# A change to a kernel

A Trainium2 kernel in raw Bass. Each change is traced through the code before it is run; then its result is given, and at the end why.

## The inputs

The reference program's inputs, by name, type and shape:

~~~text
x: float32 [6250, 256]
src: int32 [100000]
dst: int32 [100000]
L0_gnn_w0: float32 [256, 256]
L0_gnn_w1: float32 [256, 256]
L0_mix_Wq: float32 [256, 256]
L0_mix_Wkv: float32 [512, 256]
L0_mix_Wproj: float32 [256, 256]
L0_mix_bproj: float32 [256]
L0_ffn_W_gat: float32 [256, 16]
L0_ffn_att_src: float32 [4, 4]
L0_ffn_att_dst: float32 [4, 4]
L0_ffn_b_gat: float32 [16]
L0_ffn_ln_gamma: float32 [16]
L0_ffn_ln_beta: float32 [16]
L0_ffn_W1: float32 [4, 256, 512]
L0_ffn_b1: float32 [4, 512]
L0_ffn_W2: float32 [4, 512, 256]
L0_ffn_b2: float32 [4, 256]
L0_ffn_edge_index: int32 [2, 131072]
~~~

## The kernel

This version passes the check below. Parts that the changes do not touch are left out, as marked.

~~~python
# ... lines 1 to 8 stand in the diff
BANK = 512
N, D = 6250, 256
NB = -(-N // P)
TAIL = N - (NB - 1) * P
NPAD = NB * P
C = D // P
HEAD = 32
EPS = 1e-5
NE, F = 4, 512
FC = F // P
GH, GC = 4, 4
HW = GH * GC
ROW = HW + GH
# ... lines 22 to 39 stand in the diff
        self.tensor, self.words, self.at = tensor, words, 0
    def take(self, n, dtype=F32):
        words = n if dtype in (F32, I32) else -(-n // 2)
        a = self.at
        self.at += words
        assert self.at <= self.words, (self.at, self.words)
        ap = self.tensor[:, a:a + words]
        return ap if dtype is F32 else ap.bitcast(dtype)[:, 0:n]
class Steps:
    def __init__(self, eng, sem):
        self.eng, self.sem, self.base, self.k, self.turn = eng, sem, 0, 0, None
    def value(self):
        return self.base + self.k if self.turn is None else self.turn + (self.base + self.k)
    def did(self, ins):
        ins.then_inc(self.sem, 1)
        self.k += 1
    def settle(self):
        self.eng.wait_ge(self.sem, self.value())
    def do(self, ins):
        self.did(ins)
        self.settle()
    def enter(self, i, per_turn):
        self.base, self.k, self.turn = self.base + self.k, 0, i * per_turn
    def leave(self, turns, per_turn):
        assert self.k == per_turn, (self.k, per_turn)
        self.base, self.k, self.turn = self.base + turns * per_turn, 0, None
def layer(nc, io):
    ctx = ExitStack()
    with ctx:
        sem_names = []
        def sem(name):
            sem_names.append(name)
            return ctx.enter_context(nc.semaphore(name))
        def sb(name, cols, dtype=F32, rows=P):
            return ctx.enter_context(nc.sbuf_tensor(name, [rows, cols], dtype))
        msg_d = nc.dram_tensor("messages", (NPAD, D), F32, kind="Internal").ap()
        q_d = nc.dram_tensor("q_t", (P, C * NPAD), F32, kind="Internal").ap()
        xt_d = nc.dram_tensor("x2n_t", (P, C * NPAD), F32, kind="Internal").ap()
        row_d = nc.dram_tensor("gat_rows", (NPAD, ROW), F32, kind="Internal").ap()
# ... lines 79 to 93 stand in the diff
        w2 = ffn.take(NE * FC * D)
        xt3 = ffn.take(2 * C * P)
        hT = ffn.take(2 * F)
        outb = ffn.take(D)
# ... lines 98 to 110 stand in the diff
        ident = sb("ident", P)
        ident_b = sb("ident_b", P, BF16)
        ident_big = sb("ident_big", P, BF16)
        ones = sb("ones", P)
        ones16 = sb("ones16", 1, F16)
        before = sb("before", P)
        headmask = sb("headmask", P)
        cnt, off, til, cumt, base, totf = (sb(n, NB) for n in ("cnt", "off", "til", "cumt", "base", "totf"))
        tot = sb("tot", NB, I32)
# ... lines 120 to 141 stand in the diff
        xn2, xnT2 = ga.take(D), ga.take(D)
        hrow = ga.take(NB * ROW)
        ad_tmp = ga.take(NB * HW)
        dm = ga.take(NB * 2 * GH)
        rg = ga.take(G * ROW)
        st_gat = ga.take(G, I32)
# ... lines 148 to 176 stand in the diff
        kexp_ready, v_ready, k_ready, qexp_ready, q_ready = (sem(n) for n in (
            "kexp_ready", "v_ready", "k_ready", "qexp_ready", "q_ready"))
        msg_ready, msg_stored, msg_free, q_stored, q_free = (sem(n) for n in (
            "msg_ready", "msg_stored", "msg_free", "q_stored", "q_free"))
        ctx_used, ctx_done = sem("ctx_used"), sem("ctx_done")
        ctx_masked, cp_psum, cp_ready = sem("ctx_masked"), sem("cp_psum"), sem("cp_ready")
        q_back, den_psum, qn_ready, at_psum, at_added = (sem(n) for n in (
            "q_back", "den_psum", "qn_ready", "at_psum", "at_added"))
        conv_staged = sem("conv_staged")
        row_in = [sem(f"row_in{k}") for k in range(G)]
        conv_oh, conv_psum, conv_added = sem("conv_oh"), sem("conv_psum"), sem("conv_added")
        x2_ready = sem("x2_ready")
        xn2_ready, xt2_psum, xt2_ready, xt2_stored, xt2_free, h_psum = (sem(n) for n in (
# ... lines 190 to 203 left out
        def hold(eng, s, value):
            eng.wait_ge(s, value)
            eng.sem_inc(marks, 1)
        def columns(engine, row, at, n, most):
            return nc.values_load_multi_w_load_instructions(
                row[0:1, bass.ds(at, n)], engines=[engine], min_val=0, max_val=most,
                skip_runtime_bounds_check_because="they are columns of blocks, below the last block by construction")[1]
# ... lines 211 to 213 left out
        def _(sp):
            def load_edges(g):
                t, s = io["edges"][g]
                for dst, src in ((tg, t), (sr, s)):
                    sp.dma_start(dst[0:g.full, 0:g.T],
                                 src[0:g.full * g.T].rearrange("(p t) -> p t", t=g.T)).then_inc(edges_in[g], 16)
                    if g.rest:
                        sp.dma_start(dst[g.full:g.full + 1, 0:g.rest],
                                     src[g.full * g.T:g.E].rearrange("(p t) -> p t", t=g.rest)
                                     ).then_inc(edges_in[g], 16)
            sp.wait_ge(pads_set[CONV], 2)
# ... lines 225 to 228 left out
            sp.dma_start(x_sb[0:TAIL, (NB - 1) * D:], io["x"][(NB - 1) * P:N, :]).then_inc(x_in, 16)
# ... lines 230 to 233 left out
            for dst, src in ((w_kv, "WkvT"), (w_q, "WqT"), (w_p, "WprojT")):
                sp.dma_start(dst.rearrange("p (c n) -> p c n", c=C), io[src].rearrange(chunked, p=P)).then_inc(w_in, 16)
            sp.dma_start(bp_row[:], io["bproj"].rearrange("(a n) -> a n", a=1)).then_inc(w_in, 16)
            sp.dma_start(b1_col[:], io["b1T"]).then_inc(small_in, 16)
# ... lines 238 to 243 stand in the diff
                hold(sp, msg_ready, t + 2)
                sp.dma_start(msg_d[bass.ds(t * P, P), :], msgb).then_inc(msg_stored, 16)
                hold(sp, q_ready, t + 2)
                sp.dma_start(q_dv[:, :, bass.ds(t * P, P)], qq.rearrange("p (c n) -> p c n", c=C)).then_inc(q_stored, 16)
                hold(sp, msg_stored, t * 16 + 16)
                sp.sem_inc(msg_free, 1)
                hold(sp, q_stored, t * 16 + 16)
                sp.sem_inc(q_free, 1)
# ... lines 252 to 259 stand in the diff
            with sp.Fori(0, NB) as t:
                hold(sp, xt2_ready, t + 1)
                sp.dma_start(xt_dv[:, :, bass.ds(t * P, P)], xnT2.rearrange("p (c n) -> p c n", c=C)).then_inc(xt2_stored, 16)
                hold(sp, xt2_stored, t * 16 + 16)
                sp.sem_inc(xt2_free, 1)
            sp.wait_ge(hrow_ready, 1)
            sp.dma_start(row_d.rearrange("(t p) r -> p t r", p=P), hrow.rearrange("p (t r) -> p t r", r=ROW)).then_inc(hrow_stored, 16)
            sp.wait_ge(m_ready, GAT.NT // HALF)
            sp.dma_start(w1.rearrange("p (c n) -> p c n", c=C), io["W1"].rearrange(chunked, p=P)).then_inc(ffn_in, 16)
            sp.dma_start(w2.rearrange("p (c n) -> p c n", c=NE * FC), io["W2"].rearrange(chunked, p=P)).then_inc(ffn_in, 16)
# ... lines 270 to 272 left out
            sp.sem_inc(out_free, 1)
# ... lines 274 to 285 left out
        def _(pool):
            gp = nc.gpsimd
# ... lines 288 to 305 left out
            gp.tensor_scalar(ident_big[:], ident[:], BIG, None, ALU.mult).then_inc(const_ready, 1)
            for h in range(P // HEAD):
                pool.wait_ge(const_ready, 11 + h)
                gp.memset(headmask[h * HEAD:(h + 1) * HEAD, h * HEAD:(h + 1) * HEAD], 1.0).then_inc(const_ready, 1)
            pool.wait_ge(const_ready, 11 + P // HEAD)
            for g in (CONV, GAT):
                gp.memset(idx[g][:], 0).then_inc(const_ready, 1)
                gp.memset(dlo[g][:], -1.0).then_inc(const_ready, 1)
            def gather(g, table, width, dest, stage, staged, arrived):
                with pool.Fori(0, g.NT // G) as i:
                    for k in range(G):
                        if k % HALF == 0:
                            hold(pool, staged, i * 2 + (k // HALF + 1))
                        gp.indirect_dma_start(
# ... lines 320 to 325 stand in the diff
            gather(GAT, row_d, ROW, rg, st_gat, gat_staged, gat_in)
        @block.vector
        def _(dve):
# ... lines 329 to 411 stand in the diff
                for a, w in g.chunks:
                    do(V.tensor_scalar(tmp[:, 0:w], idx[g][:, a:a + w], 255, None, ALU.bitwise_and))
                    do(V.tensor_scalar(dlo[g][:, a:a + w], tmp[:, 0:w], -1.0, None, ALU.add))
# ... lines 415 to 421 stand in the diff
                st.leave(NB, 1)
                st.settle()
                me, mo, ve, vo = dve_s[:, :, 1], dve_s[:, :, 4], dve_s[:, :, 2], dve_s[:, :, 5]
# ... lines 425 to 431 left out
                V.tensor_tensor(var[:], st2[:], st1[:], ALU.add).then_inc(var_ready[n], 1)
                dve.wait_ge(std_ready[n], 1)
                do(V.reciprocal(rstd[:], st2[:]))
            def normalise(out, t):
# ... lines 436 to 464 stand in the diff
                do(V.tensor_scalar(ks[:, c * P:(c + 1) * P], headmask[:], ps[:, 6, 256 + c:257 + c], None, ALU.mult))
            V.memset(signal_word[:], 0.0).then_inc(ctx_masked, 1)
            dve.wait_ge(cp_psum, 1)
            V.tensor_copy(cpw[:, 0:D], ps[:, 3, 0:D]).then_inc(cp_ready, 1)
# ... lines 469 to 501 stand in the diff
                dve.wait_ge(xt2_psum, t + 1)
                normalise(xn2, t).then_inc(xn2_ready, 1)
            dve.wait_ge(h_psum, NB)
# ... lines 505 to 520 left out
            with dve.Fori(0, GAT.NT // G) as i:
                ats = columns(DVE, dm_at, i * G, G, dm_most)
                for k in range(G + 1):
# ... lines 524 to 527 left out
                    if k:
                        j = k - 1
                        m4 = mx[:, (j % 4) * GH:(j % 4 + 1) * GH]
                        dst = dm[:, bass.ds(ats[j] + GH, GH)]
# ... lines 532 to 548 left out
            def onehots(par, first):
# ... lines 550 to 605 left out
            do(V.memset(hrow[:, 0:NB * NE], 0.0))
            for e in range(NE):
                for j in range(NE):
# ... lines 609 to 615 stand in the diff
            do(V.reciprocal(st1[:], st1[:]))
            do(V.tensor_tensor(g3, g3, st1[:].rearrange("p (t a) -> p t a", a=1).broadcast_to((P, NB, NE)), ALU.mult))
            dve.sem_inc(y_taken, 2)
            with dve.Fori(0, NB) as t:
                hold(dve, out_free, t + 1)
                for e in range(NE):
                    dve.wait_ge(y_psum, t * NE + (e + 3))
                    if e:
                        dve.wait_ge(y_taken, t * NE + (e + 2))
                    V.scalar_tensor_tensor(outb, ps[:, 6 + e % 2, 0:D], gate[:, bass.ds(t * NE + e, 1)],
                                           outb if e else nodes(x_sb, t), ALU.mult, ALU.add).then_inc(y_taken, 1)
        @block.scalar
        def _(act):
            A = nc.scalar.activation
# ... lines 630 to 637 left out
            def take_block(t, last=False):
                act.wait_ge(kv_psum, t + 1)
                act.wait_ge(ctx_used, t + 1)
                A(kexp, ps[:, 5, 0:D], ACT.Exp).then_inc(kexp_ready, 1)
                A(vv, ps[:, 5, D:2 * D], ACT.Copy).then_inc(v_ready, 1)
# ... lines 643 to 645 left out
                A(msgb, ps[:, 4, D:2 * D], ACT.Copy).then_inc(msg_ready, 1)
                act.wait_ge(q_psum, t + 1)
                A(qexp, ps[:, 7, 0:D], ACT.Exp).then_inc(qexp_ready, 1)
                if not last:
                    take_xt(t + 2)
# ... lines 651 to 666 stand in the diff
                act.wait_ge(xt2_free, t + 1)
                A(xnT2, ps[:, 3, 0:D], ACT.Copy).then_inc(xt2_ready, 1)
            act.wait_ge(hrow_ready, 1)
# ... lines 670 to 673 left out
            with act.Fori(0, GAT.NT // G) as i:
                for h in range(2):
# ... lines 676 to 679 left out
                    act.wait_ge(max_psum, i * G + (h + 1) * HALF)
# ... lines 681 to 695 left out
            with act.Fori(0, NB) as t:
                for e in range(NE):
                    act.wait_ge(hid_psum, t * NE + (e + 1))
                    act.wait_ge(y_psum, t * NE + (e + 1))
                    for c in range(FC):
                        ins = A(hT[:, (e % 2) * F + c * P:(e % 2) * F + (c + 1) * P],
# ... lines 702 to 704 left out
        def _(pe):
            M = nc.tensor.matmul
            def transposed(src):
                for c in range(C):
                    ins = nc.tensor.transpose(ps[:, 3, c * P:(c + 1) * P], src[:, c * P:(c + 1) * P], ident[:])
                return ins
            def chunks(out, left, right):
                for c in range(C):
                    ins = M(out, left[c], right[c], start=(c == 0), stop=(c == C - 1))
                return ins
            def cut(ap, w):
                return [ap[:, c * w:(c + 1) * w] for c in range(C)]
# ... lines 717 to 748 stand in the diff
            pe.wait_ge(sorts[CONV]["block_known"], 1)
            M(ps[:, 6, :], zero16[:], iota_t[:, 0:BANK], start=True, stop=False, skip_group_check=True)
            pe.sem_inc(ctx_used, 1)
            pe.wait_ge(xn_ready, 1)
            transposed(xn).then_inc(xt_psum, 1)
            def project(t, rows_, last=False):
                pe.wait_ge(xt_ready, t + 1)
                chunks(ps[:, 5, :], cut(xnT, P), cut(w_kv, 512)).then_inc(kv_psum, 1)
                pe.wait_ge(msg_ready, t + 1)
                chunks(ps[:, 4, :], cut(xnT, P), cut(w_wk, 512)).then_inc(w_psum, 1)
                pe.wait_ge(q_ready, t + 1)
                for o in range(C):
                    ins = chunks(ps[:, 7, o * P:(o + 1) * P],
# ... lines 762 to 768 left out
                for c in range(C):
                    one = slice(c * P, (c + 1) * P)
                    M(ps[:, 6, c * P:(c + 1) * P], vv[0:rows_, one], kk[0:rows_, one], start=False, stop=last,
                      skip_group_check=True)
                    ins = M(ps[:, 6, 256 + c:257 + c], kk[0:rows_, one], ones[0:rows_, 0:1], start=False, stop=last,
                            skip_group_check=True)
                ins.then_inc(ctx_used, 1)
            pe.sem_inc(msg_ready, 1)
            pe.sem_inc(q_ready, 1)
            with pe.Fori(0, NB - 1) as t:
                project(t, P)
# ... lines 780 to 811 stand in the diff
            with pe.Fori(0, NB) as t:
                pe.wait_ge(xn2_ready, t + 1)
                transposed(xn2).then_inc(xt2_psum, 1)
                pe.wait_ge(xt2_ready, t + 1)
                out = flat[:, bass.ds(t * HW, HW)]
                chunks(out, cut(xnT2, P), cut(w_g, HW)).then_inc(h_psum, 1)
# ... lines 818 to 820 left out
            pe.sem_inc(max_psum, G)
            four = ident_big[:].rearrange("p (a n) -> p a n", a=1).broadcast_to((P, GH, P))
            with pe.Fori(0, GAT.NT // G) as i:
                for k in range(G):
                    bank = 4 + k % 4
# ... lines 826 to 830 left out
                    for h in range(GH):
                        s1 = sbf[:, k * GH + h:k * GH + h + 1].broadcast_to((P, P))
                        ins = M(ps[:, bank, h * P:(h + 1) * P], s1, ident_b[:], start=False, stop=(h == GH - 1))
# ... lines 834 to 836 left out
            def turn_onehots(b, par):
                pe.wait_ge(oh_ready, b * HALF + HALF)
                for k in range(HALF):
                    ins = nc.tensor.transpose(ps[:, 4 + k // 4, (k % 4) * P:(k % 4 + 1) * P],
                                              ohf[par][:, k * P:(k + 1) * P], ident[:])
                ins.then_inc(ohT_psum, 1)
            def fetch_targets(b):
                ats = columns(PE, dm_at, b * HALF, HALF, dm_most)
                pe.wait_ge(ohT_ready, b + 1)
                for k in range(HALF):
                    ins = M(ps[:, 6, k * 2 * GH:(k + 1) * 2 * GH], ohT[:, k * P:(k + 1) * P],
                            dm[:, bass.ds(ats[k], 2 * GH)], start=True, stop=True)
                ins.then_inc(dm_psum, 1)
            def sum_messages(b, par):
                ats = columns(PE, sum_at, b * HALF, HALF, sum_most)
                pe.wait_ge(m_ready, b + 1)
                for k in range(HALF):
                    ins = M(flat[:, bass.ds(ats[k], ROW)], ohf[par][:, k * P:(k + 1) * P],
# ... lines 855 to 872 left out
            def hidden(e, par):
                for f in range(FC):
                    at = e * F + f * P
# ... lines 876 to 932 left out
~~~

## The check

Each version is built for the chip and then run in the instruction-level simulator with its race detector on. The run must end, and the outputs must be finite and agree with the reference within bounds. A version can fail by a data race, a semaphore race, a deadlock, NaN or inf, wrong values, a read of memory that it has not written, or a refusal by the build. The simulator fills memory that was never written with NaN and refuses most reads of bytes that still belong to an earlier tile.

## Change 1, to the kernel above

~~~diff
--- before.py
+++ after.py
@@ -1,8 +1,8 @@
 from contextlib import ExitStack
 import concourse.bass as bass
 from concourse import mybir
-F32, I32, F16, BF16, U16 = (mybir.dt.float32, mybir.dt.int32, mybir.dt.float16, mybir.dt.bfloat16,
-                            mybir.dt.uint16)
+F32, I32, I16, F16, BF16, U16 = (mybir.dt.float32, mybir.dt.int32, mybir.dt.int16, mybir.dt.float16,
+                                 mybir.dt.bfloat16, mybir.dt.uint16)
 DVE, PE = mybir.EngineType.DVE, mybir.EngineType.PE
 ALU, ACT, AX = mybir.AluOpType, mybir.ActivationFunctionType, mybir.AxisListType
 P = 128
@@ -22,18 +22,22 @@
 G = 16
 BIG = 1e30
 HALF = 8
+RING = 4
 PER_BANK = 25
 class Graph:
-    def __init__(self, edges):
+    def __init__(self, edges, turns):
         self.E = edges
-        self.T = 2 * -(-edges // (2 * P))
+        self.turns = turns
+        self.per_turn = 2 * -(-edges // (2 * P * turns))
+        self.T = self.per_turn * turns
         most = (edges + NB * (P - 1)) // P
         self.NT = -(-most // G) * G
         self.chunks = [(a, min(BANK, self.NT - a)) for a in range(0, self.NT, BANK)]
         self.full = edges // self.T
         self.rest = edges - self.full * self.T
 CONSTS = 9 + 2 + P // HEAD + 4
-CONV, GAT = Graph(100000), Graph(131072)
+CONV = Graph(100000, NB)
+GAT = Graph(131072, CONV.NT // G)
 TM, NTM = max(CONV.T, GAT.T), max(CONV.NT, GAT.NT)
 class Carve:
     def __init__(self, tensor, words):
@@ -79,15 +83,20 @@
         q_dv = q_d.rearrange("p (c n) -> p c n", c=C)
         xt_dv = xt_d.rearrange("p (c n) -> p c n", c=C)
         x_sb = sb("x_sb", NB * D)
-        arena_words = max(NB * D + 9 * TM + NTM, GAT.NT * ROW)
+        sort_words = 3 * TM + TM // 2 + NTM + TM + (3 * (CONV.T + GAT.T)) // 2 + 2 * (CONV.T + GAT.T)
+        arena_words = max(NB * D + sort_words, GAT.NT * ROW)
         arena_t = sb("arena", arena_words)
         arena = Carve(arena_t, arena_words)
         acc = arena.take(NB * D)
         tg, sr, tmp = (arena.take(TM, I32) for _ in range(3))
-        bk, oh = arena.take(TM, F16), arena.take(TM, F16)
+        oh = arena.take(TM, F16)
         cum = arena.take(NTM)
-        pos, slo, shi = (arena.take(TM) for _ in range(3))
-        hi, lo = arena.take(TM), arena.take(TM)
+        pos = arena.take(TM)
+        bk = {g: arena.take(g.T, F16) for g in (CONV, GAT)}
+        slo = {g: arena.take(g.T, F16) for g in (CONV, GAT)}
+        shi = {g: arena.take(g.T, F16) for g in (CONV, GAT)}
+        hi = {g: arena.take(g.T) for g in (CONV, GAT)}
+        lo = {g: arena.take(g.T) for g in (CONV, GAT)}
         rows_all = arena_t[:, 0:GAT.NT * ROW]
         ffn = Carve(arena_t, arena_words)
         w1 = ffn.take(C * NE * F)
@@ -98,13 +107,14 @@
         b2_row = ffn.take(NE * D)[0:1, :]
         idx = {CONV: sb("conv_idx", CONV.NT + G, I32), GAT: sb("gat_idx", GAT.NT + G, I32)}
         dlo = {CONV: sb("conv_dlo", CONV.NT + G, F16), GAT: sb("gat_dlo", GAT.NT + G, F16)}
-        conv_at = sb("conv_at", CONV.NT, I32, 1)
-        dm_at = sb("dm_at", GAT.NT, I32, 1)
-        sum_at = sb("sum_at", GAT.NT, I32, 1)
+        conv_at = sb("conv_at", CONV.NT + 1, I16, 1)
+        dm_at = sb("dm_at", GAT.NT, I16, 1)
+        sum_at = sb("sum_at", GAT.NT, I16, 1)
         iota_t = sb("iota_t", NTM, F16)
-        slot1h = [sb(f"slot1h{k}", NTM, F16) for k in range(2)]
-        put_hi = [sb(f"put_hi{k}", P, F16) for k in range(2)]
-        put_lo = [sb(f"put_lo{k}", P, F16) for k in range(2)]
+        slot1h = [sb(f"slot1h{k}", NTM, F16) for k in range(RING)]
+        lo1h = [sb(f"lo1h{k}", P, F16) for k in range(RING)]
+        put_hi = [sb(f"put_hi{k}", P, F16) for k in range(RING)]
+        put_lo = [sb(f"put_lo{k}", P, F16) for k in range(RING)]
         iota_p = sb("iota_p", P, F16)
         iota_b = sb("iota_b", 64)
         zero16 = sb("zero16", P, F16)
@@ -120,22 +130,25 @@
         bcol = sb("bcol", 1)
         cmpb = slot1h[0]
         signal_word = sb("signal_word", 1)
-        stat = sb("stat", NB * 6)
+        stat = cum[:, 0:NB * 6]
         mean, var, rstd, st1, st2 = (sb(n, NB) for n in ("mean", "var", "rstd", "st1", "st2"))
-        shared_words = 7040
+        shared_words = 6416
         shared_t = sb("shared", shared_words)
         ph = Carve(shared_t, shared_words)
+        xn, kk, qexp = (ph.take(D) for _ in range(3))
+        ks = ph.take(C * P)
+        cpw = ph.take(C * D)
+        bp_row = ph.take(D)[0:1, :]
+        cv = Carve(shared_t, shared_words)
+        cv.at = ph.at
         w_wk = ph.take(C * 512)
         w_kv = ph.take(C * 512)
         w_q = ph.take(C * D)
         w_p = ph.take(C * D)
-        xn, xnT, kexp, kk, vv, qexp, qq, msgb = (ph.take(D) for _ in range(8))
-        ks, cbt = ph.take(C * P), ph.take(C * P)
-        cpw = ph.take(C * D)
-        bp_row = ph.take(D)[0:1, :]
-        cv = Carve(shared_t, shared_words)
+        xnT, kexp, vv, qq, msgb = (ph.take(D) for _ in range(5))
+        cbt = ph.take(C * P)
         rows = cv.take(G * D)
-        oh1 = [cv.take(P) for _ in range(2)]
+        oh1 = [cv.take(P) for _ in range(RING)]
         st_conv = cv.take(G, I32)
         ga = Carve(shared_t, shared_words)
         w_g = ga.take(C * HW)
@@ -148,29 +161,31 @@
         sbf = ga.take(G * GH, BF16)
         nohb = [ga.take(P, BF16) for _ in range(4)]
         mx = ga.take(4 * GH)
-        ohf = [ga.take(HALF * P) for _ in range(2)]
-        ohT = ga.take(HALF * P)
+        ga_one = Carve(arena_t, arena_words)
+        ga_one.at = GAT.NT * ROW
+        ohf = [ga_one.take(HALF * P) for _ in range(2)]
+        ohT = ga_one.take(HALF * P)
         zz, ee = ga.take(HALF * GH), ga.take(HALF * GH)
         msg = ga.take(HALF * ROW)
         den = ga.take(NB * GH)
         eself = ga.take(NB * GH)
         b1_col = sb("b1_col", NE * FC)
         smalls = sb("smalls", 5 * HW)
-        gate = sb("gate", NB * NE)
+        gate = ga.take(NB * NE)
         ps = ctx.enter_context(nc.psum_tensor("ps", [P, 8, BANK], F32))
         def nodes(ap, t, w=D):
             return ap[:, bass.ds(t * w, w)]
         const_ready = sem("const_ready")
         edges_in = {CONV: sem("conv_edges_in"), GAT: sem("gat_edges_in")}
-        pads_set = {CONV: sem("conv_pads_set")}
+        pads_set = {CONV: sem("conv_pads_set"), GAT: sem("gat_pads_set")}
         x_in, w_in, wg_in, ffn_in, small_in = (sem(n) for n in ("x_in", "w_in", "wg_in", "ffn_in", "small_in"))
         x_pad = sem("x_pad")
         dve_step, act_step, marks = sem("dve_step"), sem("act_step"), sem("marks")
         sorts = {}
         for g, nm in ((CONV, "conv"), (GAT, "gat")):
             sorts[g] = {k: sem(f"{nm}_{k}") for k in
-                        ("counted", "prefix", "based", "basecol", "compared", "blocks", "block_known",
-                         "onehots", "placed", "sorted")}
+                        ("unpacked", "counted", "prefix", "based", "basecol", "compared", "blocks",
+                         "block_known", "onehots", "puts", "placed", "sorted")}
         var_ready, std_ready = [sem("var1"), sem("var2")], [sem("std1"), sem("std2")]
         xn_ready, xt_psum, xt_ready = sem("xn_ready"), sem("xt_psum"), sem("xt_ready")
         kv_psum, w_psum, q_psum = sem("kv_psum"), sem("w_psum"), sem("q_psum")
@@ -238,6 +253,8 @@
             for k, name in enumerate(("att_src", "att_dst", "b_gat", "gamma", "beta")):
                 src = io[name].rearrange("(a n) -> a n", a=1).broadcast_to((P, HW))
                 sp.dma_start(smalls[:, k * HW:(k + 1) * HW], src).then_inc(small_in, 16)
+            sp.wait_ge(pads_set[GAT], 2)
+            load_edges(GAT)
             sp.sem_inc(msg_free, 1)
             sp.sem_inc(q_free, 1)
             with sp.Fori(0, NB) as t:
@@ -252,8 +269,7 @@
             with sp.Fori(0, NB) as t:
                 hold(sp, qn_ready, t + 1)
                 sp.dma_start(qexp.rearrange("p (c n) -> p c n", c=C), q_dv[:, :, bass.ds(t * P, P)]).then_inc(q_back, 16)
-            sp.wait_ge(sorts[CONV]["sorted"], 1)
-            load_edges(GAT)
+                hold(sp, q_back, t * 16 + 16)
             sp.wait_ge(x2_ready, 1)
             sp.dma_start(w_g.rearrange("p (c n) -> p c n", c=C), io["W_gat"].rearrange(chunked, p=P)).then_inc(wg_in, 16)
             sp.sem_inc(xt2_free, 1)
@@ -320,6 +336,9 @@
                             out=dest[:, k * width:(k + 1) * width], out_offset=None, in_=table,
                             in_offset=bass.IndirectOffsetOnAxis(ap=stage[:, k:k + 1], axis=0),
                         ).then_inc(arrived[k], 16)
+            pool.wait_ge(sorts[CONV]["unpacked"], 1)
+            gp.memset(tg[:], 8191).then_inc(pads_set[GAT], 1)
+            gp.memset(sr[:], 0).then_inc(pads_set[GAT], 1)
             pool.wait_ge(msg_stored, 16 * NB)
             gather(CONV, msg_d, D, rows, st_conv, conv_staged, row_in)
             pool.wait_ge(hrow_stored, 16)
@@ -329,83 +348,83 @@
             V = nc.vector
             st = Steps(dve, dve_step)
             do = st.do
-            def sort_prepare(g):
-                s, T, NT = sorts[g], g.T, g.NT
-                tg_, sr_, tmp_, bk_, oh_ = tg[:, 0:T], sr[:, 0:T], tmp[:, 0:T], bk[:, 0:T], oh[:, 0:T]
-                cum_, pos_, slo_, shi_, hi_, lo_ = (a[:, 0:T] for a in (cum, pos, slo, shi, hi, lo))
+            def unpack_edges(g):
+                s, T = sorts[g], g.T
+                tg_, sr_, tmp_, cum_ = (a[:, 0:T] for a in (tg, sr, tmp, cum))
                 dve.wait_ge(edges_in[g], 64 if g.rest else 32)
                 do(V.tensor_scalar(tmp_, tg_, 7, None, ALU.logical_shift_right))
-                do(V.tensor_copy(bk_, tmp_))
+                do(V.tensor_copy(bk[g], tmp_))
                 do(V.tensor_scalar(tg_, tg_, P - 1, None, ALU.bitwise_and))
-                do(V.tensor_scalar(lo_, tg_, 1.0, 1 / 2048, ALU.add, ALU.mult))
+                do(V.tensor_scalar(lo[g], tg_, 1.0, 1 / 2048, ALU.add, ALU.mult))
                 do(V.tensor_scalar(sr_, sr_, float(N - 1), None, ALU.min))
                 do(V.tensor_scalar(tmp_, sr_, 7, None, ALU.bitwise_and))
                 do(V.tensor_scalar(cum_, tmp_, 256 / 2048, None, ALU.mult))
-                do(V.tensor_tensor(lo_, lo_, cum_, ALU.add))
+                do(V.tensor_tensor(lo[g], lo[g], cum_, ALU.add))
                 do(V.tensor_scalar(tmp_, sr_, 3, None, ALU.logical_shift_right))
-                do(V.tensor_copy(hi_, tmp_))
-                do(V.memset(pos_, 0.0))
-                with dve.Fori(0, NB) as b:
-                    st.enter(b, 1)
-                    st.settle()
-                    st.did(V.tensor_scalar(oh_, bk_, iota_b[:, bass.ds(b, 1)], 0.0, ALU.is_equal, ALU.add,
-                                           accum_out=cnt[:, bass.ds(b, 1)]))
-                st.leave(NB, 1)
-                st.settle()
+                V.tensor_copy(hi[g], tmp_).then_inc(s["unpacked"], 1)
+            def count_block(g, b):
+                st.did(V.tensor_scalar(oh[:, 0:g.T], bk[g], iota_b[:, bass.ds(b, 1)], 0.0, ALU.is_equal, ALU.add,
+                                       accum_out=cnt[:, bass.ds(b, 1)]))
+            def block_offsets(g):
+                s = sorts[g]
                 V.tensor_copy(off[:], cnt[:]).then_inc(s["counted"], 1)
                 dve.wait_ge(s["prefix"], 1)
-                do(V.tensor_scalar(tot[:], ps[:, 6, 64:64 + NB], 127.0, None, ALU.add))
+                do(V.tensor_scalar(tot[:], ps[:, 2, 64:64 + NB], 127.0, None, ALU.add))
                 do(V.tensor_scalar(tot[:], tot[:], 7, None, ALU.logical_shift_right))
                 do(V.tensor_copy(til[:], tot[:]))
                 do(V.tensor_tensor_scan(cumt[:], til[:], til[:], 0.0, ALU.add, ALU.max))
                 do(V.tensor_tensor(base[:], cumt[:], til[:], ALU.subtract))
-                V.scalar_tensor_tensor(off[:], base[:], float(P), ps[:, 6, 0:NB], ALU.mult, ALU.add
+                V.scalar_tensor_tensor(off[:], base[:], float(P), ps[:, 2, 0:NB], ALU.mult, ALU.add
                                        ).then_inc(s["based"], 1)
                 dve.wait_ge(s["based"], 1)
-                with dve.Fori(0, NB) as b:
-                    st.enter(b, 3)
-                    st.settle()
-                    do(V.tensor_scalar(oh_, bk_, iota_b[:, bass.ds(b, 1)], None, ALU.is_equal))
-                    st.did(V.tensor_tensor_scan(cum_, oh_, oh_, off[:, bass.ds(b, 1)], ALU.add, ALU.max))
-                    hold(dve, dve_step, st.value())
-                    st.did(V.copy_predicated(pos_, oh_.bitcast(U16), cum_))
-                st.leave(NB, 3)
-                st.settle()
-                do(V.tensor_scalar(tmp_, pos_, -1.0, None, ALU.add))
-                do(V.tensor_scalar(tg_, tmp_, P - 1, None, ALU.bitwise_and))
-                do(V.tensor_copy(slo_, tg_))
-                do(V.tensor_scalar(tmp_, tmp_, 7, None, ALU.arith_shift_right))
-                do(V.tensor_copy(shi_, tmp_))
                 dve.wait_ge(s["basecol"], 1)
-                do(V.tensor_copy(bcol[0:NB, :], ps[0:NB, 6, 128:129]))
-                V.tensor_scalar(cmpb[0:NB, 0:NT], iota_t[0:NB, 0:NT], bcol[0:NB, :], None, ALU.is_ge
+                do(V.tensor_copy(bcol[0:NB, :], ps[0:NB, 2, 128:129]))
+                V.tensor_scalar(cmpb[0:NB, 0:g.NT], iota_t[0:NB, 0:g.NT], bcol[0:NB, :], None, ALU.is_ge
                                 ).then_inc(s["compared"], 1)
                 dve.wait_ge(s["blocks"], 1)
                 for q, (a, w) in enumerate(g.chunks):
-                    blk = ps[0:1, q, 0:w]
+                    blk = ps[0:1, 3 + q, 0:w]
                     if g is CONV:
-                        do(V.tensor_scalar(conv_at[:, a:a + w], blk, -1.0, float(D), ALU.add, ALU.mult))
+                        do(V.tensor_scalar(conv_at[:, a + 1:a + 1 + w], blk, -1.0, float(D), ALU.add, ALU.mult))
                     else:
                         do(V.tensor_scalar(dm_at[:, a:a + w], blk, -1.0, float(2 * GH), ALU.add, ALU.mult))
-                        do(V.tensor_scalar(sum_at[:, a:a + w], blk, float(PER_BANK), float(BANK - PER_BANK * ROW),
+                        do(V.tensor_scalar(cum[0:1, 0:w], blk, float(PER_BANK), float(BANK - PER_BANK * ROW),
                                            ALU.is_gt, ALU.mult))
-                        do(V.tensor_scalar(cum[0:1, 0:w], blk, -1.0, float(ROW), ALU.add, ALU.mult))
-                        do(V.tensor_tensor(sum_at[:, a:a + w], sum_at[:, a:a + w], cum[0:1, 0:w], ALU.add))
+                        do(V.tensor_scalar(tmp[0:1, 0:w], blk, -1.0, float(ROW), ALU.add, ALU.mult))
+                        do(V.tensor_tensor(sum_at[:, a:a + w], cum[0:1, 0:w], tmp[0:1, 0:w], ALU.add))
+                if g is CONV:
+                    do(V.memset(conv_at[:, 0:1], 0))
                 V.memset(signal_word[:], 0.0).then_inc(s["block_known"], 1)
-            def sort_place(g):
+                do(V.memset(pos[:], 0.0))
+            def slots_of_block(g, b):
+                oh_, cum_, pos_ = oh[:, 0:g.T], cum[:, 0:g.T], pos[:, 0:g.T]
+                st.did(V.tensor_scalar(oh_, bk[g], iota_b[:, bass.ds(b, 1)], None, ALU.is_equal))
+                yield
+                st.settle()
+                st.did(V.tensor_tensor_scan(cum_, oh_, oh_, off[:, bass.ds(b, 1)], ALU.add, ALU.max))
+                yield
+                hold(dve, dve_step, st.value())
+                st.did(V.copy_predicated(pos_, oh_.bitcast(U16), cum_))
+                yield
+            def split_slots(g):
+                T = g.T
+                st.settle()
+                do(V.tensor_scalar(tmp[:, 0:T], pos[:, 0:T], -1.0, None, ALU.add))
+                do(V.tensor_scalar(tg[:, 0:T], tmp[:, 0:T], P - 1, None, ALU.bitwise_and))
+                do(V.tensor_copy(slo[g], tg[:, 0:T]))
+                do(V.tensor_scalar(tmp[:, 0:T], tmp[:, 0:T], 7, None, ALU.arith_shift_right))
+                do(V.tensor_copy(shi[g], tmp[:, 0:T]))
+            def place_column(g, n, k):
                 s = sorts[g]
-                dve.wait_ge(s["block_known"], 1)
-                with dve.Fori(0, g.T // 2) as i:
-                    for k in range(2):
-                        col = bass.ds(i * 2 + k, 1)
-                        dve.wait_ge(s["placed"], i * 2 + (k + 1))
-                        V.tensor_scalar(slot1h[k][:, 0:g.NT], iota_t[:, 0:g.NT], shi[:, col], None,
-                                        ALU.is_equal).then_inc(s["onehots"], 1)
-                        V.tensor_scalar(put_hi[k][:], iota_p[:], slo[:, col], hi[:, col], ALU.is_equal,
-                                        ALU.mult).then_inc(s["onehots"], 1)
-                        V.tensor_scalar(put_lo[k][:], iota_p[:], slo[:, col], lo[:, col], ALU.is_equal,
-                                        ALU.mult).then_inc(s["onehots"], 1)
-                dve.wait_ge(s["placed"], g.T + 3)
+                col = bass.ds(n + k, 1)
+                dve.wait_ge(s["placed"], n + (k + 1))
+                V.tensor_scalar(slot1h[k % RING][:, 0:g.NT], iota_t[:, 0:g.NT], shi[g][:, col], None,
+                                ALU.is_equal).then_inc(s["onehots"], 1)
+                V.tensor_scalar(lo1h[k % RING][:], iota_p[:], slo[g][:, col], None, ALU.is_equal
+                                ).then_inc(s["onehots"], 1)
+            def take_sorted(g):
+                s = sorts[g]
+                dve.wait_ge(s["placed"], g.T + RING + 1)
                 for q, (a, w) in enumerate(g.chunks):
                     do(V.tensor_scalar(cum[:, a:a + w], ps[:, q, 0:w], 2048.0, None, ALU.mult))
                 do(V.tensor_copy(idx[g][:, 0:g.NT], cum[:, 0:g.NT]))
@@ -415,7 +434,7 @@
                 V.tensor_scalar(idx[g][:, 0:g.NT], idx[g][:, 0:g.NT], 8, None, ALU.logical_shift_right
                                 ).then_inc(s["sorted"], 1)
             def layernorm_stats(n):
-                dve_s = stat[:].rearrange("p (t s) -> p t s", s=6)
+                dve_s = stat.rearrange("p (t s) -> p t s", s=6)
                 with dve.Fori(0, NB) as t:
                     st.enter(t, 1)
                     st.did(V.bn_stats(stat[:, bass.ds(t * 6, 6)], nodes(x_sb, t)))
@@ -436,29 +455,43 @@
                 return V.tensor_scalar(out, nodes(x_sb, t), mean[:, bass.ds(t, 1)], rstd[:, bass.ds(t, 1)],
                                        ALU.subtract, ALU.mult)
             dve.wait_ge(const_ready, CONSTS)
-            sort_prepare(CONV)
+            unpack_edges(CONV)
+            with dve.Fori(0, NB) as b:
+                st.enter(b, 1)
+                st.settle()
+                count_block(CONV, b)
+            st.leave(NB, 1)
+            st.settle()
+            block_offsets(CONV)
             dve.wait_ge(x_in, 32)
             layernorm_stats(0)
+            unpack_edges(GAT)
+            dve.wait_ge(sorts[GAT]["unpacked"], 1)
             normalise(xn, 0).then_inc(xn_ready, 1)
             def elu_parts(t, last=False):
                 if not last:
                     dve.wait_ge(xt_psum, t + 1)
                     normalise(xn, t + 1).then_inc(xn_ready, 1)
+                for _ in slots_of_block(CONV, t):
+                    pass
+                st.settle()
                 dve.wait_ge(kexp_ready, t + 1)
                 do(V.tensor_scalar(kexp, kexp, 1.0, None, ALU.min))
                 dve.wait_ge(ctx_used, t + 1)
                 dve.wait_ge(v_ready, t + 1)
                 V.scalar_tensor_tensor(kk, ps[:, 5, 0:D], 0.0, kexp, ALU.max, ALU.add).then_inc(k_ready, 1)
+                count_block(GAT, t)
                 dve.wait_ge(qexp_ready, t + 1)
                 do(V.tensor_scalar(qexp, qexp, 1.0, None, ALU.min))
                 dve.wait_ge(q_free, t + 1)
                 V.scalar_tensor_tensor(qq, ps[:, 7, 0:D], 0.0, qexp, ALU.max, ALU.add).then_inc(q_ready, 1)
             with dve.Fori(0, NB - 1) as t:
-                st.enter(t, 2)
+                st.enter(t, 6)
                 elu_parts(t)
-            st.leave(NB - 1, 2)
+            st.leave(NB - 1, 6)
             elu_parts(NB - 1, last=True)
-            sort_place(CONV)
+            split_slots(CONV)
+            block_offsets(GAT)
             dve.wait_ge(ctx_done, 1)
             for c in range(C):
                 do(V.tensor_tensor(cbt[:, c * P:(c + 1) * P], ps[:, 6, c * P:(c + 1) * P], headmask[:], ALU.mult))
@@ -469,33 +502,60 @@
             V.tensor_copy(cpw[:, D:], ps[:, 7, 0:D]).then_inc(cp_ready, 1)
             dve.sem_inc(qn_ready, 1)
             with dve.Fori(0, NB) as t:
-                st.enter(t, 2)
-                dve.wait_ge(den_psum, t + 1)
-                do(V.tensor_scalar(xn, ps[:, 5, 0:D], 1e-6, None, ALU.max))
-                do(V.reciprocal(xn, xn))
-                dve.wait_ge(q_back, t * 16 + 16)
-                V.tensor_tensor(kk, qexp, xn, ALU.mult).then_inc(qn_ready, 1)
-                dve.wait_ge(at_psum, t + 1)
-                V.tensor_tensor(nodes(x_sb, t), nodes(x_sb, t), ps[:, 4, 0:D], ALU.add).then_inc(at_added, 1)
+                st.enter(t, 3)
+                slots = slots_of_block(GAT, t)
+                for k in range(CONV.per_turn):
+                    place_column(CONV, t * CONV.per_turn, k)
+                    if k in (1, 6, 11):
+                        next(slots)
+            st.leave(NB, 3)
+            take_sorted(CONV)
+            split_slots(GAT)
+            dve.wait_ge(msg_stored, 16 * NB)
+            dve.wait_ge(q_stored, 16 * NB)
+            dve.sem_inc(conv_added, RING - 1)
+            dve.sem_inc(at_added, 1)
+            def conv_onehot(i, k):
+                dve.wait_ge(conv_psum, i * G + (k + 1))
+                V.tensor_scalar(oh1[k % RING], iota_p[:], dlo[CONV][:, bass.ds(i * G + k, 1)], None,
+                                ALU.is_equal).then_inc(conv_oh, 1)
+            def conv_add(i, k, at):
+                dst = acc[:, bass.ds(at, D)]
+                dve.wait_ge(conv_psum, i * G + (k + 1 + RING))
+                dve.wait_ge(conv_added, i * G + (k + RING))
+                V.tensor_tensor(dst, dst, ps[:, 4 + k % RING, 0:D], ALU.add).then_inc(conv_added, 1)
+            def conv_turn(i, attention):
+                ats = columns(DVE, conv_at, i * G, G, (NB - 1) * D)
+                sorted_ = 0
+                for k in range(G):
+                    conv_onehot(i, k + 2)
+                    while sorted_ < GAT.per_turn * (k + 1) // G:
+                        place_column(GAT, i * GAT.per_turn, sorted_)
+                        sorted_ += 1
+                    conv_add(i, k - 1, ats[k])
+                    if attention and k == 6:
+                        dve.wait_ge(den_psum, i + 1)
+                        do(V.tensor_scalar(xn, ps[:, 3, 0:D], 1e-6, None, ALU.max))
+                        do(V.reciprocal(xn, xn))
+                        dve.wait_ge(q_back, i * 16 + 16)
+                        V.tensor_tensor(kk, qexp, xn, ALU.mult).then_inc(qn_ready, 1)
+                    if attention and k == 14:
+                        dve.wait_ge(at_psum, i + 1)
+                        V.tensor_tensor(nodes(x_sb, i), nodes(x_sb, i), ps[:, 3, 0:D], ALU.add).then_inc(at_added, 1)
+            conv_onehot(0, 0)
+            conv_onehot(0, 1)
+            with dve.Fori(0, NB) as i:
+                st.enter(i, 2)
+                conv_turn(i, True)
             st.leave(NB, 2)
-            dve.sem_inc(conv_added, 2)
-            with dve.Fori(0, CONV.NT // G) as i:
-                ats = columns(DVE, conv_at, i * G, G, (NB - 1) * D)
-                for k in range(G + 1):
-                    if k < G:
-                        dve.wait_ge(conv_psum, i * G + (k + 1))
-                        V.tensor_scalar(oh1[k % 2], iota_p[:], dlo[CONV][:, bass.ds(i * G + k, 1)], None,
-                                        ALU.is_equal).then_inc(conv_oh, 1)
-                    if k:
-                        j = k - 1
-                        dst = acc[:, bass.ds(ats[j], D)]
-                        dve.wait_ge(conv_psum, i * G + (j + 3))
-                        dve.wait_ge(conv_added, i * G + (j + 2))
-                        V.tensor_tensor(dst, dst, ps[:, 4 + j % 2, 0:D], ALU.add).then_inc(conv_added, 1)
-            dve.wait_ge(conv_added, CONV.NT + 2)
+            with dve.Fori(NB, GAT.turns) as i:
+                conv_turn(i, False)
+            last_at = columns(DVE, conv_at, CONV.NT, 1, (NB - 1) * D)
+            conv_add(0, CONV.NT - 1, last_at[0])
+            dve.wait_ge(conv_added, CONV.NT + RING)
+            dve.wait_ge(at_added, NB + 1)
             V.scalar_tensor_tensor(x_sb[:], acc, 0.0, x_sb[:], ALU.max, ALU.add).then_inc(x2_ready, 1)
-            sort_prepare(GAT)
-            sort_place(GAT)
+            take_sorted(GAT)
             dve.wait_ge(x2_ready, 1)
             layernorm_stats(1)
             with dve.Fori(0, NB) as t:
@@ -609,7 +669,7 @@
                     if j != e:
                         do(V.tensor_tensor(st2[:], den3[:, :, j], den3[:, :, e], ALU.is_ge if j < e else ALU.is_gt))
                         do(V.tensor_tensor(rank[:, :, e], rank[:, :, e], st2[:], ALU.add))
-            g3 = gate[:].rearrange("p (t e) -> p t e", e=NE)
+            g3 = gate.rearrange("p (t e) -> p t e", e=NE)
             dve.wait_ge(gate_e, 1)
             do(V.scalar_tensor_tensor(g3, rank, 2.0, ex3, ALU.is_lt, ALU.mult))
             do(V.tensor_reduce(st1[:], g3, AX.X, ALU.add))
@@ -651,16 +711,29 @@
             with act.Fori(0, NB - 1) as t:
                 take_block(t)
             take_block(NB - 1, last=True)
-            act.wait_ge(at_added, NB)
+            def scale_column(g, n, k):
+                s = sorts[g]
+                col = bass.ds(n + k, 1)
+                hold(act, s["onehots"], n * 2 + 2 * (k + 1))
+                A(put_hi[k % RING][:], lo1h[k % RING][:], ACT.Copy, scale=hi[g][:, col])
+                A(put_lo[k % RING][:], lo1h[k % RING][:], ACT.Copy, scale=lo[g][:, col]).then_inc(s["puts"], 1)
+            with act.Fori(0, NB) as t:
+                for k in range(CONV.per_turn):
+                    scale_column(CONV, t * CONV.per_turn, k)
+            act.wait_ge(cp_ready, 2)
+            act.wait_ge(q_stored, 16 * NB)
             act.wait_ge(sorts[CONV]["sorted"], 1)
             def stage(st_, g, h, at, staged):
                 A(st_[:, h * HALF:(h + 1) * HALF], idx[g][:, bass.ds(at, HALF)], ACT.Copy).then_inc(staged, 1)
             for h in range(2):
                 stage(st_conv, CONV, h, h * HALF, conv_staged)
-            with act.Fori(0, CONV.NT // G) as i:
-                for h in range(2):
-                    hold(act, conv_psum, i * G + ((h + 1) * HALF + 2))
-                    stage(st_conv, CONV, h, i * G + (G + h * HALF), conv_staged)
+            with act.Fori(0, GAT.turns) as i:
+                for k in range(GAT.per_turn):
+                    scale_column(GAT, i * GAT.per_turn, k)
+                    for h in range(2):
+                        if k == (h + 1) * GAT.per_turn // 2 - 1:
+                            hold(act, conv_psum, i * G + ((h + 1) * HALF + RING))
+                            stage(st_conv, CONV, h, i * G + (G + h * HALF), conv_staged)
             std(1)
             with act.Fori(0, NB) as t:
                 act.wait_ge(xt2_psum, t + 2)
@@ -717,32 +790,31 @@
             def sort_offsets(g):
                 s = sorts[g]
                 pe.wait_ge(s["counted"], 1)
-                M(ps[:, 6, 0:NB], before[:], cnt[:], start=True, stop=True)
-                M(ps[:, 6, 64:64 + NB], ones[:], cnt[:], start=True, stop=True).then_inc(s["prefix"], 1)
+                M(ps[:, 2, 0:NB], before[:], cnt[:], start=True, stop=True)
+                M(ps[:, 2, 64:64 + NB], ones[:], cnt[:], start=True, stop=True).then_inc(s["prefix"], 1)
                 pe.wait_ge(s["based"], 1)
-                M(ps[0:NB, 6, 128:129], base[0:1, :], ones[0:1, 0:1], start=True, stop=True).then_inc(s["basecol"], 1)
+                M(ps[0:NB, 2, 128:129], base[0:1, :], ones[0:1, 0:1], start=True, stop=True).then_inc(s["basecol"], 1)
                 pe.wait_ge(s["compared"], 1)
                 for q, (a, w) in enumerate(g.chunks):
-                    ins = M(ps[0:1, q, 0:w], ones16[0:NB, 0:1], cmpb[0:NB, a:a + w], start=True, stop=True)
+                    ins = M(ps[0:1, 3 + q, 0:w], ones16[0:NB, 0:1], cmpb[0:NB, a:a + w], start=True, stop=True)
                 ins.then_inc(s["blocks"], 1)
-            def clear(bank, w, **kw):
+            def clear(bank, w):
                 return M(ps[:, bank, 0:w], zero16[:], iota_t[:, 0:w], start=True, stop=False, skip_group_check=True)
-            def sort_place(g):
-                s = sorts[g]
-                pe.wait_ge(s["block_known"], 1)
-                pe.sem_inc(s["placed"], 2)
+            def sort_begin(g):
+                pe.sem_inc(sorts[g]["placed"], RING)
                 for q, (a, w) in enumerate(g.chunks):
                     clear(q, w)
-                with pe.Fori(0, g.T // 2) as i:
-                    for k in range(2):
-                        pe.wait_ge(s["onehots"], i * 6 + 3 * (k + 1))
-                        for put in (put_hi[k], put_lo[k]):
-                            for q, (a, w) in enumerate(g.chunks):
-                                ins = M(ps[:, q, 0:w], put[:], slot1h[k][:, a:a + w], start=False, stop=False,
-                                        skip_group_check=True)
-                        ins.then_inc(s["placed"], 1)
+            def place_column(g, n, k):
+                s = sorts[g]
+                pe.wait_ge(s["puts"], n + (k + 1))
+                for put in (put_hi[k % RING], put_lo[k % RING]):
+                    for q, (a, w) in enumerate(g.chunks):
+                        ins = M(ps[:, q, 0:w], put[:], slot1h[k % RING][:, a:a + w], start=False, stop=False,
+                                skip_group_check=True)
+                ins.then_inc(s["placed"], 1)
+            def sort_end(g):
                 M(ps[:, 0, 0:1], zero16[:], iota_t[:, 0:1], start=False, stop=True,
-                  skip_group_check=True).then_inc(s["placed"], 1)
+                  skip_group_check=True).then_inc(sorts[g]["placed"], 1)
             pe.wait_ge(const_ready, CONSTS)
             sort_offsets(CONV)
             pe.wait_ge(w_in, 16 * 6)
@@ -780,32 +852,51 @@
             project(NB - 1, TAIL, last=True)
             pe.wait_ge(ctx_used, NB + 1)
             pe.sem_inc(ctx_done, 1)
-            sort_place(CONV)
+            sort_offsets(GAT)
             pe.wait_ge(ctx_masked, 1)
             M(ps[:, 3, 0:D], cbt[:, 0:P], w_p[:, 0:D], start=True, stop=True)
             M(ps[:, 7, 0:D], cbt[:, P:2 * P], w_p[:, D:2 * D], start=True, stop=True).then_inc(cp_psum, 1)
+            sort_begin(CONV)
+            with pe.Fori(0, NB) as t:
+                for k in range(CONV.per_turn):
+                    place_column(CONV, t * CONV.per_turn, k)
+            sort_end(CONV)
             pe.wait_ge(cp_ready, 2)
-            with pe.Fori(0, NB) as t:
-                pe.wait_ge(q_back, t * 16 + 16)
-                for c in range(C):
-                    ins = M(ps[:, 5, c * P:(c + 1) * P], ks[:, c * P:(c + 1) * P], qexp[:, c * P:(c + 1) * P],
-                            start=True, stop=True)
-                ins.then_inc(den_psum, 1)
-                pe.wait_ge(qn_ready, t + 2)
-                for c in range(C):
-                    M(ps[:, 4, 0:D], kk[:, c * P:(c + 1) * P], cpw[:, c * D:(c + 1) * D], start=(c == 0), stop=False)
-                M(ps[:, 4, 0:D], ones[0:1, :], bp_row[:], start=False, stop=True).then_inc(at_psum, 1)
-            pe.wait_ge(at_added, NB)
-            pe.sem_inc(conv_psum, 2)
-            with pe.Fori(0, CONV.NT // G) as i:
+            pe.wait_ge(sorts[CONV]["sorted"], 1)
+            sort_begin(GAT)
+            M(ps[:, 4 + RING - 1, 0:D], zero16[:], iota_t[:, 0:D], start=True, stop=True).then_inc(conv_psum, 1)
+            pe.wait_ge(conv_psum, 1)
+            pe.sem_inc(conv_psum, RING - 1)
+            def conv_turn(i, attention):
+                sorted_ = 0
                 for k in range(G):
                     pe.wait_ge(conv_oh, i * G + (k + 1))
                     pe.wait_ge(row_in[k], i * 16 + 16)
                     pe.wait_ge(conv_added, i * G + (k + 1))
-                    M(ps[:, 4 + k % 2, 0:D], oh1[k % 2], rows[:, k * D:(k + 1) * D], start=True,
+                    M(ps[:, 4 + k % RING, 0:D], oh1[k % RING], rows[:, k * D:(k + 1) * D], start=True,
                       stop=True).then_inc(conv_psum, 1)
-            sort_offsets(GAT)
-            sort_place(GAT)
+                    if attention and k == 1:
+                        pe.wait_ge(q_back, i * 16 + 16)
+                        pe.wait_ge(at_added, i + 1)
+                        for c in range(C):
+                            ins = M(ps[:, 3, c * P:(c + 1) * P], ks[:, c * P:(c + 1) * P],
+                                    qexp[:, c * P:(c + 1) * P], start=True, stop=True)
+                        ins.then_inc(den_psum, 1)
+                    if attention and k == 9:
+                        pe.wait_ge(qn_ready, i + 2)
+                        for c in range(C):
+                            M(ps[:, 3, 0:D], kk[:, c * P:(c + 1) * P], cpw[:, c * D:(c + 1) * D], start=(c == 0),
+                              stop=False)
+                        M(ps[:, 3, 0:D], ones[0:1, :], bp_row[:], start=False, stop=True).then_inc(at_psum, 1)
+                    while sorted_ < GAT.per_turn * (k + 1) // G:
+                        place_column(GAT, i * GAT.per_turn, sorted_)
+                        sorted_ += 1
+            with pe.Fori(0, NB) as i:
+                conv_turn(i, True)
+            with pe.Fori(NB, GAT.turns) as i:
+                conv_turn(i, False)
+            sort_end(GAT)
+            pe.wait_ge(sorts[GAT]["sorted"], 1)
             flat = ps[:, 0:2, :].rearrange("p b n -> p (b n)")
             pe.wait_ge(wg_in, 16)
             pe.sem_inc(xt2_psum, 1)
~~~

### Trace

1. The diff, hunk by hunk:
 - I16 is imported. RING=4 and `Graph(edges, turns)` set new T.
 - The arena layout is new: per-graph bk/slo/shi/hi/lo, `stat` inside `cum`, `ohf`/`ohT` at arena word GAT.NT*ROW, and `gate` in `ga`.
 - `conv_at`, `dm_at`, `sum_at` become I16; `conv_at` gets one extra leading column.
 - slot1h, lo1h, put_hi, put_lo and oh1 get rings of 4.
 - `shared` is cut to 6416 words and reordered.
 - SP loads GAT edges early; Pool pads them.
 - DVE interleaves sorting with projection, and GAT sorting with convolution.
 - ACT scales the one-hots (`puts`).
 - PE moves offsets to banks 2 and 3+q, attention to bank 3, conv to banks 4..7.

2. Sizes. NB=49, TAIL=106. CONV: per_turn=2*ceil(100000/12544)=16, T=784, NT=832, 52 groups of 16. GAT: turns=52, per_turn=2*ceil(131072/13312)=20, T=1040, NT=1072. Chunks are 2 and 3. Both per_turn values divide by 4, so `k % RING` is continuous over turns. Columns placed are 49*16=784 and 52*20=1040, the whole of each. Loads: CONV full=127, rest=432; GAT full=126, rest=32, hence 64 counts each.

3. Carves. sort_words=3120+520+1072+1040+2736+3648=12136, exactly the takes. Arena=24680 words. `ga_one` ends at 21440+3072=24512, inside. Shared: up to bp_row 1792; cv 1792+4096+512+16=6416, exact; ph ends 1792+3072+1280+256=6400.

4. SBUF total in bytes: x_sb 50176, arena 98720, idx 7744, dlo 3872, at-rows 5954, iota_t 2144, slot1h 8576, three P rings 3072, iota_p/iota_b/zero16 768, idents to headmask 2562, small NB columns with bcol and signal 1380, mean to st2 980, shared 25664, b1_col and smalls 384. Sum 211996. Padding each to 32 bytes adds about 452, giving 212448. The usable space is about 212,800. It fits narrowly.

5. Are I16 rows legal? Largest values: conv 48*256=12288, dm 384, sum 972; all fit. `values_load_multi_w_load_instructions` reads them as registers. The Trainium skill does not say which widths a register load takes. No printed line refuses it; the question stays as a risk.

6. F16 contents. shi<=1071, slo<=127, bk<=63, hi<=781, and 2048*lo<=7*256+128=1920: all exact. A [P,1] scalar at its own dtype is legal for VectorE by the Trainium skill's vector page, and slot1h and lo1h each use only one such scalar. ACT takes a [128,1] pointer scale, per the ScalarE page, and hi/lo are F32.

7. GAT edges. Pool waits `unpacked` of CONV, whose producer follows the settled reads of tg and sr. It memsets both, pads_set reaches 2, SP loads, and DVE waits 64. No wait in this chain needs later DVE work. `stat` in `cum` is finished before `unpack_edges(GAT)` writes cum, since layernorm_stats ends in `do`.

8. Step counts. elu_parts: 3 from slots, kexp, count_block, qexp = 6, matching `st.enter(t, 6)`. Placing: three next() calls at k=1,6,11 give 3. Conv attention gives 2. `oh` rewritten by count_block follows `st.settle()`.

9. In the CONV placing loop no settle precedes the new `oh` write at k=1 of the next turn. Could the previous copy_predicated still read oh? Column 16t+1 waits placed>=16t+2. With 4 preloaded, that means column 16t-3 (previous k=13) is placed. Its one-hots were issued after copy_predicated at k=11 on the same in-order queue, and went through ACT's hold and PE's `puts`. Ordered.

10. Ring for placing. Column m waits placed>=m+1, so m-4 is finished by PE. That covers slot1h and put_*; lo1h was read by ACT before `puts`. PE waits puts>=m+1, each given by put_lo after put_hi on strict FIFO ACT. ACT waits onehots>=2(m+1). Final: placed>=T+5 equals 4+T+1.

11. Banks for offsets. `sort_offsets(CONV)` uses 2, 3, 4; PE next waits w_in and block_known before other work. GAT uses 2 and, beyond `compared`, 3, 4, 5; DVE issues `compared` after waiting for the last kexp, v and qexp; ACT's msgb read of bank 4 precedes qexp. Context bank 6 is no longer hit. Reads of 3..5 are settled before `ctx_masked`, which gates M into bank 3.

12. Shared overlays. rows covers weights, xnT, kexp, vv, qq. ACT stages only after cp_ready 2, q_stored 16*49 and sorted; Pool also waits msg_stored. oh1 covers msgb and cbt: DVE waits msg_stored, and cp_psum came earlier. bp_row, ks, cpw, kk, qexp, xn lie below 1792 and survive the gathers.

13. Conv counts. conv_psum starts 1+3=4; conv_added starts 3. Dummy j=-1: waits conv_psum>=4 and conv_added>=3, reads bank 7, written with zeros over 0:D, adds at conv_at[0]=0. Tile 3 (bank 7) waits conv_added>=4, after that add. Tile j waits j+1, meaning add j-4 done. Middle, i=10,k=5: tile 164 is added with conv_at[165], the shifted entry. One-hot m waits conv_psum>=m+1, so tile m-4 has been read. Last: one-hot 833 reads a -1 pad within 848 columns; conv_add(831) uses conv_at[832]; conv_added ends 3+833=836=NT+RING.

14. Deadlock in a turn? ACT after column 9 waits conv_psum>=16i+12, tile 7. PE before tile 7 needs 20*7//16=8 columns; ACT has done 10. After column 19 it waits for tile 15; PE needs 18. DVE add m-1 needs PE's columns through step m-2, already issued. PE k=1 waits at_added>=i+1 (preset 1); DVE k=6 waits den_psum; PE k=9 waits qn_ready>=i+2; DVE k=14 waits at_psum. No cycle.

15. Attention data. SP reloads qexp only after qn_ready, hence after den reads. kk is rewritten after the previous at_psum. Bank 3 is overwritten only after qn_ready or at_added. x_sb's final update waits at_added>=50=1+49.

16. Restaging: st_conv's half changes after its eight tiles finished, so its gathers had arrived; idx is read up to column 848, its size. GAT placing in banks 0..2 begins after CONV's sorted; flat reuse follows GAT's sorted. ohf overlays hi/lo, whose last readers precede placed.

17. acc's initial fill and parts of the GAT phase are left out; the diff does not alter them.

18. No printed line yields a failure. The riskiest access is the dummy add from bank 7, closed by the zero matmul and `pe.wait_ge(conv_psum, 1)` before the increment by RING-1. The residual risks are the I16 register loads and the narrow SBUF margin, both build matters. The forecast is a pass.

Verdict before the run: it passes the check (chance of passing: 73 in 100).

### Result

The version passed the check.

## Why change 1 passed

A near version failed with a semaphore race:

~~~text
SemaphoreRace: DVE (I-1012) waits for semaphore $186 conv_psum >= 1, which can be met by PE (I-4307) (incremented it to 1) and also by PE (I-4308) (incremented it to 4): on hardware the wait may pass after either.
~~~

From that version to this one:

~~~diff
--- before.py
+++ after.py
@@ -866,4 +866,5 @@
             sort_begin(GAT)
             M(ps[:, 4 + RING - 1, 0:D], zero16[:], iota_t[:, 0:D], start=True, stop=True).then_inc(conv_psum, 1)
+            pe.wait_ge(conv_psum, 1)
             pe.sem_inc(conv_psum, RING - 1)
             def conv_turn(i, attention):
~~~

The tightest place is the start of the convolution's bank ring. PE raises `conv_psum` in two unlike ways: the zero matmul on bank 7 carries `.then_inc(conv_psum, 1)` and fires on completion, while `pe.sem_inc(conv_psum, RING - 1)` adds 3 by itself. `pe.wait_ge(conv_psum, 1)` between them fixes the sequence 0, 1, 4.

The near version lacks that line. Its message says the DVE wait `conv_psum >= 1` can be met by the increment to 1 and also by the one to 4. That is the wait in `conv_onehot(0, 0)`. The Trainium skill's PSUM page says a sequencer instruction waits only for earlier work to be dispatched, so the 3 could land before the matmul completes. With the added wait, only the matmul can meet it. The checker's rule is that an increment which a wait did not count, but which could also meet it, must be ordered after that wait or after the increments it counted; without the line, the 3 is ordered after neither.

The dummy add of bank 7 has its own guard. `conv_add(0, -1, ats[0])` waits for `conv_psum >= 4`, and no tile can raise the count before it in place of the matmul, because matmuls complete in program order. It reads zeros and adds them at `conv_at[:, 0:1]`, which is 0. A wrong sum on a chip without the wait is unlikely; not run.

The trace in hindsight. The forecast was right. Step 13 decided it, with the ring counts: 1 + 3 = 4 for `conv_psum`, a start of 3 for `conv_added`, and an end of 836 for each. Step 18 is false where the dummy add is "closed by the zero matmul and `pe.wait_ge(conv_psum, 1)`": the add waits for 4, which needs both increments in either order. The PE wait protects the DVE wait for 1 in `conv_onehot(0, 0)`, which the trace never tested against two unordered increments. The ring counts of step 13 and the SBUF sum of 211996 bytes in step 4 hold when recounted. The build's acceptance settles both doubts left open, the I16 register loads of step 5 and the narrow SBUF margin of step 4. Step 17 leaves the unprinted GAT phase unexamined.

To carry over. When a ring is primed by both an engine instruction's completion increment and a bare `sem_inc` on the same semaphore, check for each low-valued wait elsewhere that the increment it does not count, if it could also meet the wait, is ordered after that wait or after the increment it counts.
